# A change to a kernel

A Trainium2 kernel in Tile for eight cores. Each change is traced through the code before it is run; then its result is given, and at the end why.

## The inputs

From the reference program:

~~~python
kernel_name = 'mk_cond_seq_d2_seqx_r8_b1f871'
~~~

The reference program's inputs, by name, type and shape, before any split over the cores:

~~~text
x: bfloat16 [2, 512, 128]
cond_1024: bfloat16 [2, 128]
L0_cond_norm1_w: bfloat16 [128]
L0_cond_film1_w: bfloat16 [128, 256]
L0_cond_film1_b: bfloat16 [256]
L0_cond_q_w: bfloat16 [128, 128]
L0_cond_q_b: bfloat16 [128]
L0_cond_k_w: bfloat16 [128, 128]
L0_cond_k_b: bfloat16 [128]
L0_cond_v_w: bfloat16 [128, 128]
L0_cond_v_b: bfloat16 [128]
L0_cond_proj_w: bfloat16 [128, 128]
L0_cond_proj_b: bfloat16 [128]
L0_cond_norm2_w: bfloat16 [128]
L0_cond_film2_w: bfloat16 [128, 256]
L0_cond_film2_b: bfloat16 [256]
L0_cond_mlp_w1: bfloat16 [128, 512]
L0_cond_mlp_b1: bfloat16 [512]
L0_cond_mlp_w2: bfloat16 [512, 128]
L0_cond_mlp_b2: bfloat16 [128]
L1_cond_W_ada: bfloat16 [128, 128]
L1_cond_b_ada: bfloat16 [128]
L1_cond_ln1_g: bfloat16 [128]
L1_cond_ln1_b: bfloat16 [128]
L1_cond_Wqkv: bfloat16 [3072, 128]
L1_cond_qn_g: bfloat16 [64]
L1_cond_qn_b: bfloat16 [64]
L1_cond_kn_g: bfloat16 [64]
L1_cond_kn_b: bfloat16 [64]
L1_cond_Wout: bfloat16 [128, 1024]
L1_cond_mlp_g: bfloat16 [128]
L1_cond_mlp_b: bfloat16 [128]
L1_cond_Wgate: bfloat16 [8, 128]
L1_cond_fc1s: bfloat16 [8, 512, 128]
L1_cond_b1s: bfloat16 [8, 512]
L1_cond_fc2s: bfloat16 [8, 128, 512]
L1_cond_b2s: bfloat16 [8, 128]
~~~

## The kernel

This version passes the check below.

~~~python
import contextlib
from concourse import mybir
import concourse.bass as bass
from concourse.masks import make_identity
F32 = mybir.dt.float32
F16 = mybir.dt.float16
BF = mybir.dt.bfloat16
AF = mybir.ActivationFunctionType
ALU = mybir.AluOpType
AX = mybir.AxisListType
ENG = mybir.EngineType
GROUPS = [list(range(8))]
NLE = "natural_log_exp_and_others"
SAFE = 72.0
def input_shard_spec():
    return {
        "x": ("core_a", None, None),
        "cond_1024": ("core_a", None),
        "L1_cond_Wout": (None, ("core_b", "hbm")),
        "L1_cond_fc1s": (("core_a", "core_b", "hbm"), None, None),
        "L1_cond_fc2s": (("core_a", "core_b", "hbm"), None, None),
    }
def all_gather(tc, every, mine):
    with tc.collective(replica_groups=GROUPS, shared_outs=[every[:]], sems=1) as cc:
        (recv,) = cc.sems
        inc = cc.remote_dma_broadcast_einops(every[:], mine[:], remote_sem=recv, repeat="R p f -> S p R f")
        cc.wait_inc(recv, inc, acquire=[every[:]])
def all_to_all(tc, got, give):
    with tc.collective(replica_groups=GROUPS, shared_outs=[got[:]], sems=1) as cc:
        (recv,) = cc.sems
        inc = cc.remote_dma_broadcast_einops(got[:], give[:], remote_sem=recv, rearrange="R P S F -> S P R F")
        cc.wait_inc(recv, inc, acquire=[got[:]])
def kernel(tc, ins, outs):
    with tc.manual_schedule(engines={ENG.Activation, ENG.PE, ENG.DVE}):
        body(tc, ins, outs)
def body(tc, ins, outs):
    nc = tc.nc
    out = outs[0]
    I0 = lambda n: ins["L0_cond_" + n]
    I1 = lambda n: ins["L1_cond_" + n]
    V, S, T, G, SP = nc.vector, nc.scalar, nc.tensor, nc.gpsimd, nc.sync
    r1 = lambda ap, n=1: ap.rearrange("(a d) -> a d", a=n)
    with contextlib.ExitStack() as stack:
        sb = stack.enter_context(tc.sbuf_pool(name="sb", bufs=1))
        pw = stack.enter_context(tc.psum_pool(name="pw", bufs=1))
        def tl(shape, dt, name):
            return sb.tile(shape, dt, name=name)
        def scratch(shape, dt=F32):
            return pw.tile(list(shape), dt, name="w", tag="w", bufs=1)
        S.preload_act_table_set(NLE)
        wz = tl([128, 512], BF, "wz")
        V.memset(wz[:], 0.0)
        def warm(n, cols=512, alloc=scratch):
            w = alloc([128, 512])
            for _ in range(n):
                T.matmul(w[:, 0:cols], lhsT=wz[:, 0:128], rhs=wz[:, 0:cols], start=True, stop=True)
        ld = lambda o, i: SP.dma_start(out=o, in_=i)
        lg = lambda o, i: G.dma_start(out=o, in_=i)
        xall = tl([128, 4, 128], BF, "xall")
        vA = tl([4, 128], BF, "vA")
        vB0 = tl([2, 128], BF, "vB0")
        vB = tl([7, 128], BF, "vB")
        vC = tl([8, 128], BF, "vC")
        f1w = tl([128, 256], BF, "f1w")
        f2w = tl([128, 256], BF, "f2w")
        qkvw = tl([128, 3, 128], BF, "qkvw")
        projw = tl([128, 128], BF, "projw")
        projb = tl([1, 128], BF, "projb")
        w1b = tl([128, 512], BF, "w1b")
        w2b = tl([128, 4, 128], BF, "w2b")
        mlpb2 = tl([1, 128], BF, "mlpb2")
        fc1 = tl([128, 4, 128], BF, "fc1")
        fc2 = tl([128, 512], BF, "fc2")
        wq3 = tl([128, 3, 2, 128], BF, "wq3")
        wout = tl([128, 2, 128], BF, "wout")
        wada = tl([128, 128], BF, "wada")
        wgate = tl([8, 128], BF, "wgate")
        b1t = tl([128, 8, 128], BF, "b1t")
        b1r = tl([128, 128], BF, "b1r")
        b2row = tl([128, 1024], BF, "b2row")
        idf = tl([128, 128], F32, "idf")
        make_identity(nc, idf[:])
        ld(xall[:], ins["x"][0].rearrange("(p b) d -> p b d", b=4))
        lg(vA[3:4, :], ins["cond_1024"][:, :])
        ld(f1w[:], I0("film1_w")[:, :])
        ld(vA[0:1, :], r1(I0("norm1_w")))
        ld(vA[1:3, :], r1(I0("film1_b"), 2))
        ld(qkvw[:, 0, :], I0("q_w")[:, :])
        ld(qkvw[:, 1, :], I0("k_w")[:, :])
        lg(vB0[0:1, :], r1(I0("q_b")))
        lg(vB0[1:2, :], r1(I0("v_b")))
        ld(qkvw[:, 2, :], I0("v_w")[:, :])
        ld(projw[:], I0("proj_w")[:, :])
        lg(projb[:], r1(I0("proj_b")))
        ld(fc1[:], I1("fc1s")[0].rearrange("(c p) d -> p c d", p=128))
        ld(fc2[:], I1("fc2s")[0])
        ld(f2w[:], I0("film2_w")[:, :])
        ld(w1b[:], I0("mlp_w1")[:, :])
        lg(vB[0:1, :], r1(I0("norm2_w")))
        lg(vB[1:3, :], r1(I0("film2_b"), 2))
        lg(vB[3:7, :], r1(I0("mlp_b1"), 4))
        ld(w2b[:], I0("mlp_w2").rearrange("(c p) d -> p c d", p=128))
        lg(mlpb2[:], r1(I0("mlp_b2")))
        pid = SP.partition_id()
        grp = SP.snap(pid % 4)
        pv = V.partition_id()
        vgrp = V.snap(pv % 4)
        vb4 = nc.s_assert_within(V.snap((pv >> 2) * 4), 0, 4)
        pp = T.partition_id()
        pb4 = nc.s_assert_within(T.snap((pp >> 2) * 4), 0, 4)
        for c in range(3):
            ld(
                wq3[:, c, :, :],
                I1("Wqkv")[bass.ds(grp * 256 + c * 1024, 256), :].rearrange("(j p) d -> p j d", p=128),
            )
        lg(vC[0:1, :], r1(I1("b_ada")))
        lg(vC[1:2, :], r1(I1("ln1_g")))
        lg(vC[2:3, :], r1(I1("ln1_b")))
        ld(wout[:], I1("Wout")[:, :].rearrange("d (j p) -> d j p", j=2))
        ld(wada[:], I1("W_ada")[:, :])
        ld(wgate[:], I1("Wgate")[:, :])
        for i, n in enumerate(["qn_g", "qn_b", "kn_g"]):
            (lg if i == 0 else ld)(
                vC[3 + i : 4 + i, :].rearrange("a (r d) -> a r d", r=2),
                r1(I1(n)).unsqueeze(1).broadcast_to([1, 2, 64]),
            )
        ld(vC[6:7, :], r1(I1("mlp_g")))
        ld(vC[7:8, :], r1(I1("mlp_b")))
        G.memset(b1t[:], 0.0)
        G.memset(b2row[:], 0.0)
        ld(b1t[0:4], I1("b1s").rearrange("e (c p) -> c e p", c=4))
        for o, e in ((32, 3), (64, 6)):
            ld(b1r[o : o + 4, :], I1("b1s")[e].rearrange("(c p) -> c p", c=4))
        ld(b2row[0:1, :], I1("b2s").rearrange("(a e) d -> a (e d)", a=1))
        eps6 = tl([128, 1], F32, "eps6")
        V.memset(eps6[:], 1e-6)
        eps5 = tl([128, 1], F32, "eps5")
        V.memset(eps5[:], 1e-5)
        onesr = tl([1, 128], BF, "onesr")
        V.memset(onesr[:], 1.0)
        onesc = tl([128, 1], BF, "onesc")
        V.memset(onesc[:], 1.0)
        blk2 = tl([128, 2], F16, "blk2")
        V.memset(blk2[:], 0.0)
        V.memset(blk2[0:64, 0:1], 1.0)
        V.memset(blk2[64:128, 1:2], 1.0)
        idb = tl([128, 128], BF, "idb")
        V.tensor_copy(idb[:], idf[:])
        idh = tl([128, 128], F16, "idh")
        ind4 = tl([128, 4, 128], BF, "ind4")
        vp = tl([128, 4, 4, 64], F16, "vp")
        give = tl([128, 8, 136], F16, "give")
        row0 = tl([128, 128], BF, "row0")
        G.memset(row0[:], 0.0)
        G.memset(row0[0:1, :], 1.0)
        onesq = tl([128, 128], BF, "onesq")
        G.memset(onesq[:], 1.0)
        onesc2 = tl([128, 1], BF, "onesc2")
        G.memset(onesc2[:], 0.5)
        G.tensor_copy(idh[:], idf[:])
        G.memset(ind4[:], 0.0)
        for o in (0, 32, 64):
            G.tensor_copy(ind4[o : o + 4], idb[o : o + 4, o : o + 4].unsqueeze(2).broadcast_to([4, 4, 128]))
        def rsqrt(dst, src, scale, eps):
            S.activation(dst, src, AF.Ln, scale=scale, bias=eps[0 : dst.shape[0], :])
            S.activation(dst, dst, AF.Exp, scale=-0.5)
        x1 = tl([128, 128], F32, "x1")
        mine = tl([128, 128], F16, "mine")
        every = tl([128, 8, 128], F16, "every")
        eT = tl([128, 1024], BF, "eT")
        eW = tl([128, 8, 1024], BF, "eW")
        wqk = tl([128, 4, 128], F16, "wqk")
        wvh = tl([128, 2, 128], F16, "wvh")
        qg = tl([128, 2], F32, "qg")
        waT = tl([128, 136], F32, "waT")
        x1T = tl([128, 128], F32, "x1T")
        with tc.psum_pool(name="ps0", bufs=1) as ps0:
            def pt(shape=(128, 512), dt=F32):
                return ps0.tile(list(shape), dt, name="p", tag="p", bufs=7)
            warm(3)
            ss = tl([128, 5], F32, "ss")
            rs = tl([128, 5], F32, "rs")
            sqj = tl([128, 5, 128], F32, "sqj")
            xo = xall[:, bass.ds(vgrp, 1), :].rearrange("p a d -> p (a d)")
            V.scalar_tensor_tensor(sqj[:, 4, :], xo, 1.0, xo, op0=ALU.mult, op1=ALU.mult, accum_out=ss[:, 4:5])
            rsqrt(rs[:, 4:5], ss[:, 4:5], 1.0 / 128, eps6)
            xT = tl([128, 4, 128], F32, "xT")
            xtp = pt([128, 4, 128], BF)
            for b in range(4):
                T.transpose(xtp[:, b, :], xall[:, b, :], idb[:])
            for b in range(4):
                if b < 2:
                    S.activation(sqj[:, b, :], xall[:, b, :], AF.Square, accum_out=ss[:, b : b + 1])
                else:
                    V.scalar_tensor_tensor(
                        sqj[:, b, :], xall[:, b, :], 1.0, xall[:, b, :], op0=ALU.mult, op1=ALU.mult,
                        accum_out=ss[:, b : b + 1],
                    )
            rsqrt(rs[:, 0:4], ss[:, 0:4], 1.0 / 128, eps6)
            xn0 = tl([128, 128], F32, "xn0")
            V.tensor_scalar(xn0[:], xo, rs[:, 4:5], None, op0=ALU.mult)
            V.tensor_copy(xT[:], xtp[:])
            def columns(rows, n, name):
                p = pt([128, 16], BF)
                T.transpose(p[:, 0:n], rows[:], idb[0:n, 0:n])
                c = tl([128, n], F32, name)
                V.tensor_copy(c[:], p[:, 0:n])
                return c, p
            AB = tl([128, 4], F32, "AB")
            def film(j, w, nw, fb):
                fps = pt([128, 2])
                T.matmul(fps[:, 0:1], lhsT=w[:, 0:128], rhs=condb[:], start=True, stop=True)
                T.matmul(fps[:, 1:2], lhsT=w[:, 128:256], rhs=condb[:], start=True, stop=True)
                V.tensor_tensor(AB[:, 2 * j : 2 * j + 2], fps[:], fb, op=ALU.add)
                V.tensor_scalar(
                    AB[:, 2 * j : 2 * j + 1], AB[:, 2 * j : 2 * j + 1], 1.0, nw, op0=ALU.add, op1=ALU.mult
                )
            warm(4, 256)
            pA = pt([128, 16], BF)
            T.transpose(pA[:, 0:4], vA[:], idb[0:4, 0:4])
            condb = tl([128, 1], BF, "condb")
            V.tensor_copy(condb[:], pA[:, 3:4])
            cA = tl([128, 4], F32, "cA")
            V.tensor_copy(cA[:], pA[:, 0:4])
            hop = pt([128, 128])
            T.transpose(hop[:], xn0[:], idf[:])
            wps = pt([128, 2, 128], BF)
            for i in range(2):
                T.transpose(wps[:, i, :], qkvw[:, i, :], idb[:])
            wT = tl([128, 2, 128], BF, "wT")
            V.tensor_copy(wT[:], wps[:])
            pB0 = pt([128, 16], BF)
            T.transpose(pB0[:, 0:2], vB0[:], idb[0:2, 0:2])
            vcb = tl([128, 2], BF, "vcb")
            V.tensor_copy(vcb[:], pB0[:, 0:2])
            film(0, f1w, cA[:, 0:1], cA[:, 1:3])
            hTo = tl([128, 128], F32, "hTo")
            V.tensor_scalar(hTo[:], hop[:], AB[:, 0:1], AB[:, 1:2], op0=ALU.mult, op1=ALU.add)
            gps = pt([128, 128])
            T.matmul(gps[:], lhsT=wT[:, 0, :], rhs=wT[:, 1, :], start=True, stop=True)
            Gw = tl([128, 128], F32, "Gw")
            S.copy(Gw[:], gps[:])
            rrp = pt([128, 4, 128])
            for b in range(4):
                T.transpose(rrp[:, b, :], rs[:, b : b + 1].broadcast_to([128, 128]), idf[:])
            rrow = tl([128, 512], F32, "rrow")
            S.copy(rrow[:], rrp[:].rearrange("p a d -> p (a d)"))
            bqp = pt([128, 1])
            T.matmul(bqp[:], lhsT=wT[:, 1, :], rhs=vcb[:, 0:1], start=True, stop=True)
            warm(1, 256)
            qps = pt([128, 128])
            T.matmul(qps[:], lhsT=Gw[:], rhs=hTo[:], start=True, stop=True)
            bq = tl([128, 1], F32, "bq")
            V.tensor_copy(bq[:], bqp[:])
            qT = tl([128, 128], F32, "qT")
            V.tensor_scalar(qT[:], qps[:], bq[:], AB[:, 0:1], op0=ALU.add, op1=ALU.mult)
            wps2 = pt([128, 128], BF)
            T.transpose(wps2[:], qkvw[:, 2, :], idb[:])
            wvT = tl([128, 128], BF, "wvT")
            V.tensor_copy(wvT[:], wps2[:])
            warm(1, 256)
            sps = pt([128, 512])
            T.matmul(sps[:], lhsT=qT[:], rhs=xT[:].rearrange("p a d -> p (a d)"), start=True, stop=True)
            mps0 = pt([128, 128])
            T.matmul(mps0[:], lhsT=wvT[:], rhs=projw[:], start=True, stop=True)
            AM = tl([128, 2, 128], F32, "AM")
            S.activation(AM[:, 0, :], mps0[:], AF.Copy, scale=AB[:, 0:1])
            S.copy(AM[:, 1, :], mps0[:])
            sc0 = 128.0 ** -0.5
            ssb = tl([128, 512], F32, "ssb")
            mx = tl([128, 1], F32, "mx")
            V.tensor_tensor_reduce(
                out=ssb[:], in0=sps[:], in1=rrow[:], op0=ALU.mult, op1=ALU.max, scale=1.0, scalar=-3.0e38,
                accum_out=mx[:],
            )
            V.tensor_scalar(mx[:], mx[:], -sc0, None, op0=ALU.mult)
            cB, _ = columns(vB, 7, "cB")
            film(1, f2w, cB[:, 0:1], cB[:, 1:3])
            vbb = tl([128, 128], BF, "vbb")
            V.tensor_copy(vbb[:], vcb[:, 1:2].broadcast_to([128, 128]))
            Bb = tl([128, 128], F32, "Bb")
            V.tensor_copy(Bb[:], AB[:, 1:2].broadcast_to([128, 128]))
            eps_ = []
            def ept(half):
                ep = pt([128, 4, 128], BF)
                for c in range(4):
                    src = fc1[:, c, :] if half == 0 else fc2[:, c * 128 : (c + 1) * 128]
                    T.transpose(ep[:, c, :], src, idb[:])
                eps_.append(ep)
            ept(0)
            ept(1)
            up0 = pt([128, 4, 128])
            for b in range(4):
                T.matmul(up0[:, b, :], lhsT=xT[:, b, :], rhs=AM[:, 0, :], start=True, stop=True)
            p0 = tl([128, 4, 128], F32, "p0")
            den0 = tl([128, 1], F32, "den0")
            S.activation(p0[:].rearrange("p a d -> p (a d)"), ssb[:], AF.Exp, scale=sc0, bias=mx[:], accum_out=den0[:])
            w1f = tl([128, 512], F32, "w1f")
            G.tensor_copy(w1f[:], w1b[:])
            w2f = tl([128, 4, 128], F32, "w2f")
            G.tensor_copy(w2f[:], w2b[:])
            V.tensor_copy(eT[:, 0:512], eps_[0][:].rearrange("p a d -> p (a d)"))
            U = tl([128, 4, 128], F32, "U")
            S.copy(U[:].rearrange("p a d -> p (a d)"), up0[:].rearrange("p a d -> p (a d)"))
            pps = [pt([128, 2, 128]), pt([128, 2, 128])]
            pT = tl([128, 4, 128], F32, "pT")
            for b in range(4):
                T.transpose(pps[b % 2][:, b // 2, :], p0[:, b, :], idf[:])
            for b in range(4):
                if b % 2 == 0:
                    V.tensor_scalar(pT[:, b, :], pps[0][:, b // 2, :], rs[:, b : b + 1], None, op0=ALU.mult)
                else:
                    S.activation(pT[:, b, :], pps[1][:, b // 2, :], AF.Copy, scale=rs[:, b : b + 1])
            V.tensor_copy(eT[:, 512:1024], eps_[1][:].rearrange("p a d -> p (a d)"))
            all_gather(tc, eW, eT)
            rd0 = tl([128, 1], F32, "rd0")
            V.reciprocal(rd0[:], den0[:])
            sil = tl([128, 1], F32, "sil")
            S.activation(sil[:], cA[:, 3:4], AF.Exp, scale=-1.0)
            cps = pt([128, 128])
            T.matmul(cps[:], lhsT=vbb[:], rhs=projw[:], start=True, stop=False)
            T.matmul(cps[:], lhsT=onesr[:], rhs=projb[:], start=False, stop=False)
            T.matmul(cps[:], lhsT=Bb[:], rhs=AM[:, 1, :], start=False, stop=True)
            xc = tl([128, 128], F32, "xc")
            V.tensor_tensor(xc[:], xo, cps[:], op=ALU.add)
            ops = pt([128, 128])
            for b in range(4):
                T.matmul(ops[:], lhsT=pT[:, b, :], rhs=U[:, b, :], start=(b == 0), stop=(b == 3))
            x1a = tl([128, 128], F32, "x1a")
            V.scalar_tensor_tensor(x1a[:], ops[:], rd0[:], xc[:], op0=ALU.mult, op1=ALU.add)
            ss2 = tl([128, 1], F32, "ss2")
            V.scalar_tensor_tensor(sqj[:, 0, :], x1a[:], 1.0, x1a[:], op0=ALU.mult, op1=ALU.mult, accum_out=ss2[:])
            wqp = pt([128, 4, 128], BF)
            for c in range(2):
                for j in range(2):
                    T.transpose(wqp[:, 2 * c + j, :], wq3[:, c, j, :], idb[:])
            wqf = tl([128, 8, 64], F32, "wqf")
            V.tensor_copy(wqf[:], wqp[:].rearrange("p a (h d) -> p (a h) d", d=64))
            rsqrt(ss2[:], ss2[:], 1.0 / 128, eps6)
            S.preload_act_table(AF.Gelu)
            wvp = pt([128, 2, 128], BF)
            for j in range(2):
                T.transpose(wvp[:, j, :], wq3[:, 2, j, :], idb[:])
            S.copy(wvh[:], wvp[:])
            xn2 = tl([128, 128], F32, "xn2")
            V.tensor_scalar(xn2[:], x1a[:], ss2[:], None, op0=ALU.mult)
            warm(1, 256)
            misc = pt([128, 544], BF)
            T.transpose(misc[:, 0:128], wada[:], idb[:])
            T.transpose(misc[:, 128:136], wgate[:], idb[0:8, 0:8])
            for j in range(2):
                T.transpose(misc[:, 256 + 128 * j : 384 + 128 * j], wout[:, j, :], idb[:])
            xp = pt([128, 128])
            T.matmul(xp[:], lhsT=idf[:], rhs=x1a[:], start=True, stop=False)
            T.matmul(xp[:], lhsT=onesr[:], rhs=mlpb2[:], start=False, stop=False)
            warm(2, 256)
            h2p = pt([128, 128])
            T.transpose(h2p[:], xn2[:], idf[:])
            h2T = tl([128, 128], F32, "h2T")
            V.tensor_scalar(h2T[:], h2p[:], AB[:, 2:3], AB[:, 3:4], op0=ALU.mult, op1=ALU.add)
            V.tensor_scalar(sil[:], sil[:], 1.0, None, op0=ALU.add)
            V.reciprocal(sil[:], sil[:])
            V.tensor_tensor(sil[:], sil[:], cA[:, 3:4], op=ALU.mult)
            V.tensor_copy(waT[:], misc[:, 0:136])
            woT = tl([128, 2, 136], F16, "woT")
            V.tensor_copy(woT[:, :, 0:128], misc[:, 256:512].rearrange("p (j d) -> p j d", j=2))
            wgb = tl([128, 8], BF, "wgb")
            V.tensor_copy(wgb[:], misc[:, 128:136])
            wsum = tl([128, 8], F32, "wsum")
            V.reduce_sum(wsum[:], wqf[:], axis=AX.X)
            V.tensor_scalar(wsum[:], wsum[:], 1.0 / 64, None, op0=ALU.mult)
            warm(3, 256)
            uT = tl([128, 4, 128], F32, "uT")
            upA = []
            for c in range(4):
                upA.append(pt([128, 128]))
                T.matmul(upA[c][:], lhsT=w1f[:, c * 128 : (c + 1) * 128], rhs=h2T[:], start=True, stop=True)
            for c in range(4):
                S.activation(uT[:, c, :], upA[c][:], AF.Gelu, bias=cB[:, 3 + c : 4 + c])
            S.preload_act_table_set(NLE)
            for c in range(4):
                T.matmul(xp[:], lhsT=uT[:, c, :], rhs=w2f[:, c, :], start=False, stop=(c == 3))
            shp = pt([128, 24])
            T.matmul(shp[:, 0:1], lhsT=waT[:, 0:128], rhs=sil[:], start=True, stop=True)
            for j in range(2):
                T.matmul(shp[:, 8 + 8 * j : 16 + 8 * j], lhsT=wout[:, j, :], rhs=wgb[:], start=True, stop=True)
            st1 = tl([128, 6], F32, "st1")
            mv1 = tl([128, 2], F32, "mv1")
            V.bn_stats(st1[:], xp[:])
            V.bn_aggr(mv1[:], st1[:])
            cCp = pt([128, 8], BF)
            T.transpose(cCp[:], vC[:], idb[0:8, 0:8])
            cC = tl([128, 8], F32, "cC")
            V.tensor_copy(cC[:], cCp[:])
            rsqrt(mv1[:, 1:2], mv1[:, 1:2], 1.0, eps5)
            def layer_norm(xn, x, nm):
                st = tl([128, 6], F32, "st" + nm)
                mv = tl([128, 2], F32, "mv" + nm)
                V.bn_stats(st[:], x)
                V.bn_aggr(mv[:], st[:])
                rsqrt(mv[:, 1:2], mv[:, 1:2], 1.0, eps5)
                V.tensor_scalar(xn[:], x, mv[:, 0:1], mv[:, 1:2], op0=ALU.subtract, op1=ALU.mult)
            lnb = tl([128, 1], F32, "lnb")
            V.scalar_tensor_tensor(lnb[:], shp[:, 0:1], cC[:, 0:1], cC[:, 2:3], op0=ALU.add, op1=ALU.add)
            xn3 = tl([128, 128], F32, "xn3")
            V.tensor_scalar(xn3[:], xp[:], mv1[:, 0:1], mv1[:, 1:2], op0=ALU.subtract, op1=ALU.mult)
            warm(44, 64)
            h3p = pt([128, 128])
            T.transpose(h3p[:], xn3[:], idf[:])
            warm(6, 256)
            V.tensor_scalar(mine[:], h3p[:], cC[:, 1:2], lnb[:], op0=ALU.mult, op1=ALU.add)
            V.tensor_copy(x1[:], xp[:])
            all_gather(tc, every, mine)
            G.memset(give[:], 0.0)
            V.tensor_copy(woT[:, :, 128:136], shp[:, 8:24].rearrange("p (j d) -> p j d", j=2))
            V.tensor_tensor(
                wqk[:].rearrange("p a (h d) -> p (a h) d", d=64),
                wqf[:],
                wsum[:].unsqueeze(2).broadcast_to([128, 8, 64]),
                op=ALU.subtract,
            )
            x1p = pt([128, 128])
            T.transpose(x1p[:], x1[:], idf[:])
            V.tensor_copy(x1T[:], x1p[:])
            V.tensor_scalar(qg[:], cC[:, 3:5], cC[:, 5:6], 0.125, op0=ALU.mult, op1=ALU.mult)
            warm(28, 64)
        qn = tl([128, 2, 512], F16, "qn")
        kn = tl([128, 2, 512], F16, "kn")
        ps1 = stack.enter_context(tc.psum_pool(name="ps1", bufs=1))
        inner = contextlib.ExitStack()
        psq = inner.enter_context(tc.psum_pool(name="psq", bufs=1))
        if True:
            def two():
                return psS.tile([128, 2, 512], F32, name="s", tag="s", bufs=2)
            def one(shape, dt=F32):
                return ps1.tile(list(shape), dt, name="a", tag="a", bufs=3)
            hBf = every[:, bass.ds(pb4, 4), :]
            vw = scratch([128, 64])
            var = vw[:, 0:32].rearrange("p (j i b o) -> p j i b o", j=2, i=2, b=4)
            rv = tl([128, 2, 2, 4, 2], F16, "rv")
            rl = tl([128, 2, 2, 4, 2], F32, "rl")
            qks, sqs = [], []
            for j in range(2):
                qk = [one([128, 512]) if j else psq.tile([128, 512], F32, name=f"qk{i}", tag=f"qk{i}", bufs=1) for i in range(2)]
                for i in range(2):
                    T.matmul(qk[i][:], lhsT=wqk[:, 2 * i + j, :], rhs=hBf, start=True, stop=True)
                qks.append(qk)
                sqs.append(tl([128, 2, 512], F16, f"sq{j}"))
            raw = tl([128, 2, 2, 512], F16, "raw")
            q2 = tl([128, 2, 512], BF, "q2")
            okf = tl([128, 1], F32, "okf")
            okb = tl([128, 1], BF, "okb")
            oki = tl([1, 1], mybir.dt.int32, "oki")
            def variance(j, i):
                for b in range(4):
                    T.matmul(
                        var[:, j, i, b, :], lhsT=sqs[j][:, i, b * 128 : (b + 1) * 128], rhs=blk2[:],
                        start=True, stop=True,
                    )
            def rsq(c):
                S.activation(rl[c], var[c], AF.Ln, scale=1.0 / 64, bias=eps5[:])
                S.activation(rv[c], rl[c], AF.Exp, scale=-0.5)
            bcs = {}
            def spread(j, i):
                if j == 0:
                    bcs[j, i] = one([128, 4, 128], F16)[:]
                elif i == 0:
                    both = one([128, 2, 4, 128], F16)
                    bcs[1, 0], bcs[1, 1] = both[:, 0], both[:, 1]
                for b in range(4):
                    for o in range(2):
                        T.transpose(
                            bcs[j, i][64 * o : 64 * o + 64, b, :],
                            rv[:, j, i, b, o : o + 1].broadcast_to([128, 64]),
                            idh[:],
                        )
            def apply_q(j):
                r = bcs[j, 0].rearrange("p b n -> p (b n)")
                V.scalar_tensor_tensor(qn[:, j, :], raw[:, j, 0, :], qg[:, 0:1], r, op0=ALU.mult, op1=ALU.mult)
            def bias_q(j):
                V.tensor_scalar(qn[:, j, :], qn[:, j, :], qg[:, 1:2], None, op0=ALU.add)
            def apply_k(j, c):
                r = bcs[j, 1].rearrange("p b n -> p (b n)")
                V.tensor_tensor(kn[:, j, c], raw[:, j, 1, c], r[:, c], op=ALU.mult)
            pes = {}
            sps_ = {}
            def smm(j, b, n=0):
                sp_ = two()
                if n:
                    warm(n, 256, lambda s: sp_[:, 1, :])
                for o in range(2):
                    T.matmul(
                        sp_[:, o, :],
                        lhsT=kn[64 * o : 64 * o + 64, j, b * 128 : (b + 1) * 128],
                        rhs=qn[64 * o : 64 * o + 64, j, :],
                        start=True,
                        stop=True,
                    )
                sps_[j, b] = sp_
            def sexp(j, b, split=False):
                pe = sb.tile([128, 2, 512], BF, name="pe", tag="pe", bufs=8)
                if split:
                    for h in H:
                        S.activation(pe[:, :, h], sps_[j, b][:, :, h], AF.Exp)
                else:
                    S.activation(pe[:], sps_[j, b][:], AF.Exp)
                pes[j, b] = pe
            def scores(j, b):
                smm(j, b)
                sexp(j, b)
            def vproj(b, cp, alloc=None):
                hb = every[:, bass.ds(pb4 + b, 1), :].rearrange("p a d -> p (a d)")
                vpp = (alloc or one)([128, 256])
                T.matmul(vpp[:], lhsT=hb, rhs=wvh[:].rearrange("p j d -> p (j d)"), start=True, stop=True)
                cp(vp[:, b, :, :].rearrange("p h d -> p (h d)"), vpp[:])
            accs = {}
            oT = [tl([128, 512], F16, f"oT{j}") for j in range(2)]
            rd = [tl([128, 512], F32, f"rd{j}") for j in range(2)]
            H = [slice(0, 256), slice(256, 512)]
            def values(j, b, halves=(0, 1)):
                for hf in halves:
                    for o in range(2):
                        T.matmul(
                            accs[j, hf][64 * o : 64 * o + 64, 0, :],
                            lhsT=vp[:, b, 2 * j + o, :],
                            rhs=pes[j, b][:, o, H[hf]],
                            start=(b == 0), stop=False,
                        )
            def dens(j, p, halves=(0, 1), last=False):
                for hf in halves:
                    for o in range(2):
                        T.matmul(
                            accs[j, hf][64 * o : 64 * o + 64, 1, :], lhsT=onesq[:, 0:64], rhs=p[:, o, H[hf]],
                            start=False, stop=last,
                        )
            pairs = {}
            def pair(j, a, eng):
                p = tl([128, 2, 512], BF, f"pr{j}{a}")
                eng.tensor_tensor(p[:], pes[j, a][:], pes[j, a + 1][:], op=ALU.add)
                pairs[j, a] = p
            def norm(j, hf, act=False):
                a = accs[j, hf]
                if act:
                    S.activation(rd[j][:, H[hf]], rd[j][:, H[hf]], AF.Exp, scale=-1.0)
                else:
                    V.reciprocal(rd[j][:, H[hf]], a[:, 1, :])
                V.tensor_tensor(oT[j][:, H[hf]], a[:, 0, :], rd[j][:, H[hf]], op=ALU.mult)
            def log(j, hf):
                S.activation(rd[j][:, H[hf]], accs[j, hf][:, 1, :], AF.Ln)
            def project(pr, j, hf):
                for k in range(2):
                    c = 128 * (2 * hf + k)
                    T.matmul(
                        pr[hf][:, k, :], lhsT=oT[j][:, c : c + 128], rhs=woT[:, j, :],
                        start=(j == 0 and k == 0), stop=(j == 1 and k == 1),
                    )
            def psv(shape):
                return psq.tile(list(shape), F32, name="v0")
            def spare(shape):
                return psq.tile(list(shape), F32, name="qk1", tag="qk1", bufs=1)
            LO, HI, ALL = slice(0, 128), slice(128, 512), slice(0, 512)
            J0Q, J0K, J1 = (slice(None), 0, 0), (slice(None), 0, 1), (slice(None), 1)
            S.activation(sqs[0][:, 0, :], qks[0][0][:], AF.Square)
            V.tensor_copy(raw[:, 0, 1, :], qks[0][1][:])
            V.tensor_tensor(sqs[0][:, 1, :], raw[:, 0, 1, :], raw[:, 0, 1, :], op=ALU.mult)
            V.tensor_copy(raw[:, 0, 0, :], qks[0][0][:])
            variance(0, 0)
            S.copy(raw[:, 1, 0, :], qks[1][0][:])
            rsq(J0Q)
            vproj(0, S.copy, psv)
            warm(2, 256, spare)
            variance(0, 1)
            spread(0, 0)
            rsq(J0K)
            warm(2, 256, spare)
            S.copy(raw[:, 1, 1, :], qks[1][1][:])
            spread(0, 1)
            apply_q(0)
            apply_k(0, LO)
            bias_q(0)
            vproj(1, S.copy)
            warm(2, 256, spare)
            inner.close()
            psS = inner.enter_context(tc.psum_pool(name="psS", bufs=1))
            smm(0, 0)
            sexp(0, 0)
            apply_k(0, HI)
            for i in range(2):
                V.tensor_tensor(sqs[1][:, i, :], raw[:, 1, i, :], raw[:, 1, i, :], op=ALU.mult)
            smm(0, 1)
            vproj(2, V.tensor_copy)
            for i in range(2):
                variance(1, i)
            rsq(J1)
            vproj(3, V.tensor_copy)
            sexp(0, 1)
            smm(0, 2)
            spread(1, 0)
            spread(1, 1)
            sexp(0, 2)
            G.tensor_tensor(q2[:, 0, :], qn[:, 0, :], qn[:, 0, :], op=ALU.mult)
            apply_q(1)
            bias_q(1)
            apply_k(1, LO)
            V.tensor_tensor(q2[:, 1, :], qn[:, 1, :], qn[:, 1, :], op=ALU.mult)
            apply_k(1, HI)
            smm(0, 3)
            sexp(0, 3)
            for hf in range(2):
                accs[0, hf] = one([128, 2, 256])
            accs[1, 0] = one([128, 2, 256])
            values(0, 0)
            values(0, 1)
            smm(1, 0)
            sexp(1, 0)
            pair(0, 0, V)
            for j in range(2):
                for b in range(4):
                    T.matmul(
                        vw[:, 32 + 8 * j + 2 * b : 34 + 8 * j + 2 * b], lhsT=q2[:, j, b * 128 : (b + 1) * 128],
                        rhs=blk2[:], start=True, stop=True,
                    )
            V.reduce_max(okf[:], vw[:, 32:48], axis=AX.X)
            V.tensor_scalar(okb[:], okf[:], SAFE * SAFE / 64.0, None, op0=ALU.is_le)
            pair(0, 2, V)
            values(0, 2)
            smm(1, 1)
            sexp(1, 1)
            T.matmul(vw[0:1, 48:49], lhsT=okb[:], rhs=onesc[:], start=True, stop=True)
            V.tensor_copy(oki[:], vw[0:1, 48:49])
            values(0, 3)
            smm(1, 2)
            sexp(1, 2)
            dens(0, pairs[0, 0])
            dens(0, pairs[0, 2], last=True)
            smm(1, 3)
            sexp(1, 3, True)
            pair(1, 0, V)
            accs[1, 1] = scratch([128, 2, 256])
            for b in range(3):
                values(1, b)
            safe = nc.values_load(oki[:], engines=[ENG.PE, ENG.Activation, ENG.DVE], min_val=0, max_val=128)
            norm(0, 0)
            dens(1, pairs[1, 0])
            dens(1, pes[1, 2])
            for hf in range(2):
                values(1, 3, (hf,))
                dens(1, pes[1, 3], (hf,), True)
            log(0, 1)
            norm(0, 1, True)
            log(1, 0)
            log(1, 1)
            pr = [one([128, 2, 136]), one([128, 2, 136])]
            for hf in range(2):
                project(pr, 0, hf)
            warm(8, 128, lambda s: two()[:, 0, :])
            norm(1, 0, True)
            project(pr, 1, 0)
            norm(1, 1, True)
            warm(6, 128, one)
            project(pr, 1, 1)
            warm(3, 256, one)
            for hf in range(2):
                V.tensor_copy(give[:, bass.ds(vb4 + 2 * hf, 2), :], pr[hf][:])
            inner.close()
        with tc.If(safe != 128):
            for h in range(4):
                j, o = h // 2, h % 2
                for nb in range(4):
                    xs = one([128, 512], F32)
                    T.matmul(
                        xs[:], lhsT=qn[64 * o : 64 * o + 64, j, nb * 128 : (nb + 1) * 128],
                        rhs=kn[64 * o : 64 * o + 64, j, :], start=True, stop=True,
                    )
                    xm = sb.tile([128, 1], F32, name="xm", tag="xm", bufs=2)
                    V.reduce_max(xm[:], xs[:], axis=AX.X, negate=True)
                    xe = sb.tile([128, 4, 128], BF, name="xe", tag="xe", bufs=2)
                    xr = sb.tile([128, 1], F32, name="xr", tag="xr", bufs=2)
                    S.activation(xe[:].rearrange("p b m -> p (b m)"), xs[:], AF.Exp, bias=xm[:], accum_out=xr[:])
                    V.reciprocal(xr[:], xr[:])
                    V.tensor_scalar(xe[:], xe[:], xr[:], None, op0=ALU.mult)
                    xt = one([128, 4, 128], BF)
                    for b in range(4):
                        T.transpose(xt[:, b, :], xe[:, b, :], idb[:])
                    xp_ = sb.tile([128, 4, 128], BF, name="xp_", tag="xp_", bufs=2)
                    V.tensor_copy(xp_[:], xt[:])
                    xo_ = one([128, 128], F32)
                    for b in range(4):
                        T.matmul(
                            xo_[64 * o : 64 * o + 64, :], lhsT=vp[:, b, h, :], rhs=xp_[:, b, :],
                            start=(b == 0), stop=(b == 3),
                        )
                    V.tensor_copy(oT[j][64 * o : 64 * o + 64, nb * 128 : (nb + 1) * 128], xo_[64 * o : 64 * o + 64, :])
            px = [one([128, 2, 136]), one([128, 2, 136])]
            for hf in range(2):
                for j in range(2):
                    project(px, j, hf)
                for c in (0, 4):
                    V.tensor_copy(give[:, c + 2 * hf : c + 2 * hf + 2, :], px[hf][:])
        got = tl([128, 8, 136], F16, "got")
        all_to_all(tc, got, give)
        if True:
            ps2 = stack.enter_context(tc.psum_pool(name="ps2", bufs=1))
            tkp = one([128, 128])
            grow = [one([128, 4, 128]), one([128, 4, 128])]
            lp = scratch([128, 8])
            yp = [ps2.tile([128, 4, 128], F32, name=f"yp{k}") for k in range(2)]
            for k in range(2):
                T.matmul(
                    yp[k][:].rearrange("p a d -> p (a d)"),
                    lhsT=row0[:],
                    rhs=b2row[:, 512 * k : 512 * k + 512],
                    start=True,
                    stop=False,
                )
            fps = {}
            def fill(e):
                if e in (2, 3, 6, 7):
                    fps[e] = one([128, 4, 128])
                else:
                    fps[e] = ps2.tile([128, 4, 128], F32, name="f", tag="f", bufs=2)
                o = {2: 0, 3: 32, 6: 64}.get(e)
                w, i = (b1t[:, e, :], ind4[:]) if o is None else ((b1r[:] if o else b1t[:, 2, :])[o : o + 4], ind4[o : o + 4])
                T.matmul(
                    fps[e][:].rearrange("p a d -> p (a d)"), lhsT=w, rhs=i.rearrange("p a d -> p (a d)"),
                    start=True, stop=False,
                )
            T.matmul(tkp[:], lhsT=x1T[:], rhs=idf[:], start=True, stop=False)
            T.matmul(lp[:], lhsT=x1T[:], rhs=waT[:, 128:136], start=True, stop=False)
            for r in range(8):
                T.matmul(lp[:], lhsT=idh[:], rhs=got[:, r, 128:136], start=False, stop=(r == 7))
            for r in range(8):
                T.matmul(tkp[:], lhsT=idh[:], rhs=got[:, r, 0:128], start=False, stop=(r == 7))
            fill(0)
            fill(1)
            warm(3, 256, lambda s: grow[1][:].rearrange("p a d -> p (a d)"))
            st2 = tl([128, 6], F32, "st2")
            mv2 = tl([128, 2], F32, "mv2")
            lm = tl([128, 1], F32, "lm")
            V.reduce_max(lm[:], lp[:], axis=AX.X, negate=True)
            ge = tl([128, 8], F32, "ge")
            gs = tl([128, 1], F32, "gs")
            S.activation(ge[:], lp[:], AF.Exp, bias=lm[:], accum_out=gs[:])
            V.bn_stats(st2[:], tkp[:])
            gate = tl([128, 8], F32, "gate")
            V.reciprocal(gs[:], gs[:])
            V.tensor_scalar(gate[:], ge[:], gs[:], None, op0=ALU.mult)
            V.bn_aggr(mv2[:], st2[:])
            gall = tl([128, 8, 8], F32, "gall")
            all_gather(tc, gall, gate)
            rsqrt(mv2[:, 1:2], mv2[:, 1:2], 1.0, eps5)
            S.preload_act_table(AF.Gelu_apprx_tanh)
            tok = tl([128, 128], F32, "tok")
            V.tensor_copy(tok[:], tkp[:])
            xn4 = tl([128, 128], F32, "xn4")
            V.tensor_scalar(xn4[:], tkp[:], mv2[:, 0:1], mv2[:, 1:2], op0=ALU.subtract, op1=ALU.mult)
            gT = tl([128, 128], BF, "gT")
            gp = scratch([128, 128])
            def rows(es):
                for e in es:
                    T.transpose(grow[e // 4][:, e % 4, :], gate[:, e : e + 1].broadcast_to([128, 128]), idf[:])
            rows(range(4))
            T.transpose(gp[:], xn4[:], idf[:])
            gsb = tl([128, 8, 128], F32, "gsb")
            V.tensor_copy(gsb[:, 0, :], grow[0][:, 0, :])
            V.tensor_scalar(gT[:], gp[:], cC[:, 6:7], cC[:, 7:8], op0=ALU.mult, op1=ALU.add)
            rows(range(4, 8))
            S.copy(gsb[:, 1:4, :], grow[0][:, 1:4, :])
            S.copy(gsb[:, 4:8, :], grow[1][:])
            cms = [tl([128, 8, 128], BF, f"cm{e}") for e in range(8)]
            on_act = lambda e, r: (r == 6 and e >= 4) or (r == 5 and e == 7)
            on_pool = lambda e, r: r == 7 or (r == 6 and e < 4)
            def compare(e, a=0, n=6):
                V.tensor_tensor(
                    cms[e][:, a:n, :], gsb[:, e, :].unsqueeze(1).broadcast_to([128, n - a, 128]),
                    gall[:, a:n, e : e + 1].broadcast_to([128, n - a, 128]), op=ALU.is_lt,
                )
            for e in range(6):
                compare(e)
            for e in range(8):
                G.tensor_scalar(cms[e][:, 7, :], gsb[:, e, :], gall[:, 7, e : e + 1], None, op0=ALU.is_lt)
                if on_pool(e, 6):
                    G.tensor_scalar(cms[e][:, 6, :], gsb[:, e, :], gall[:, 6, e : e + 1], None, op0=ALU.is_lt)
            hds = {}
            def up(e):
                fp = fps[e]
                for c in range(4):
                    T.matmul(fp[:, c, :], lhsT=eW[:, e, c * 128 : (c + 1) * 128], rhs=gT[:], start=False, stop=(c == 3))
                hd = sb.tile([128, 4, 128], BF, name="hd", tag="hd", bufs=8)
                S.activation(hd[:], fp[:], AF.Gelu_apprx_tanh)
                hds[e] = hd
            def down(e):
                for c in range(4):
                    T.matmul(
                        yp[e // 4][:, e % 4, :], lhsT=hds[e][:, c, :], rhs=eW[:, e, 512 + c * 128 : 512 + (c + 1) * 128],
                        start=False, stop=(c == 3 and e % 4 == 3),
                    )
            cnt = scratch([128, 8])
            cnts = {e: cnt for e in (0, 1, 2, 3, 7)}
            def sign(e):
                for r in range(8):
                    if e < 8 and on_act(e, r):
                        S.activation(cms[e][:, r, :], gsb[:, e, :], AF.Sign, scale=-1.0, bias=gall[:, r, e : e + 1])
            def count(e):
                cnt = cnts[e]
                for r in (7, 6, 5, 0, 1, 2, 3, 4):
                    half = on_act(e, r)
                    T.matmul(
                        cnt[:, e : e + 1], lhsT=cms[e][:, r, :], rhs=(onesc2 if half else onesc)[:],
                        start=(e in (0, 4, 6, 7) and r == 7), stop=(e in (3, 5, 6, 7) and r == 4),
                    )
                    if half:
                        T.matmul(cnt[:, e : e + 1], lhsT=onesq[:], rhs=onesc2[:], start=False, stop=False)
            wm = tl([128, 8], F32, "wm")
            z = tl([128, 7, 128], BF, "z")
            def weigh(a, b):
                V.scalar_tensor_tensor(wm[:, a:b], cnts[a][:, a:b], 127.75, gate[:, a:b], op0=ALU.is_lt, op1=ALU.mult)
            def scaled(es):
                for e in es:
                    S.activation(z[:, e, :], yp[e // 4][:, e % 4, :], AF.Copy, scale=wm[:, e : e + 1])
            def merge(es):
                for e in es:
                    T.matmul(fo[:], lhsT=idb[:], rhs=z[:, e, :], start=(e == 0), stop=(e == 5))
            up(0)
            up(1)
            for e in (2, 3, 6):
                fill(e)
            up(2)
            up(3)
            fill(4)
            up(4)
            sign(4)
            fill(5)
            up(5)
            down(0)
            sign(5)
            fill(7)
            up(6)
            down(1)
            fo = one([128, 128])
            sign(6)
            count(0)
            down(2)
            up(7)
            down(3)
            count(1)
            count(2)
            down(4)
            sign(7)
            count(3)
            down(5)
            down(6)
            compare(6, 0, 3)
            weigh(0, 4)
            compare(6, 3, 6)
            cnts[4] = cnts[5] = ps2.tile([128, 8], F32, name="f", tag="f", bufs=2)
            cnts[6] = ps2.tile([128, 8], F32, name="f", tag="f", bufs=2)
            count(4)
            count(5)
            down(7)
            compare(7, 0, 2)
            weigh(4, 6)
            scaled(range(6))
            count(6)
            merge((0, 1))
            compare(7, 2, 5)
            weigh(6, 7)
            t1 = tl([128, 128], F32, "t1")
            V.scalar_tensor_tensor(t1[:], yp[1][:, 2, :], wm[:, 6:7], tok[:], op0=ALU.mult, op1=ALU.add)
            merge((2, 3))
            merge((4, 5))
            count(7)
            V.tensor_tensor(t1[:], t1[:], fo[:], op=ALU.add)
            weigh(7, 8)
            fin = tl([128, 128], BF, "fin")
            V.scalar_tensor_tensor(fin[:], yp[1][:, 3, :], wm[:, 7:8], t1[:], op0=ALU.mult, op1=ALU.add)
            fall = tl([128, 8, 128], BF, "fall")
            all_gather(tc, fall, fin)
            SP.dma_start(
                out=out.rearrange("a (p b) d -> p a b d", b=4), in_=fall[:].rearrange("p (a b) d -> p a b d", a=2)
            )
~~~

## The check

Each version is built for the chip and then run in the instruction-level simulator with its race detector on. The run must end, and the outputs must be finite and agree with the reference within bounds. A version can fail by a data race, a semaphore race, a deadlock, NaN or inf, wrong values, a read of memory that it has not written, or a refusal by the build. The simulator fills memory that was never written with NaN and refuses most reads of bytes that still belong to an earlier tile. Tile gives a tile its slot at its first write; tiles of one tag take their slots in the order in which the code first writes them, while other ready work may be reordered; a deadlock over slots is found when the kernel is built. The race detector takes semaphore waits and drains, with what follows from them, as order. Queue order serves between TensorE's matmuls and transposes, except in the row-tile case below; on another engine it does not order a compute instruction's write after an earlier compute instruction's read, whatever the distance. It also counts as data races, when nothing orders them, two engines on one PSUM bank and 32-partition quadrant, reads included; two matmuls from different row tiles of one tiling mode into one bank and quadrant; and two Pool instructions in which different Q7 cores both read or both write the same 16 partitions, the cores being counted from each operand's start partition. A wait on an engine's compute instruction covers its earlier compute instructions. Most reads of SBUF or PSUM bytes last written under another tensor's name are refused, padding included.

## Change 1, to the kernel above

~~~diff
--- before.py
+++ after.py
@@ -744,14 +744,14 @@
             V.bn_stats(st2[:], tkp[:])
             gate = tl([128, 8], F32, "gate")
             V.reciprocal(gs[:], gs[:])
+            V.bn_aggr(mv2[:], st2[:])
             V.tensor_scalar(gate[:], ge[:], gs[:], None, op0=ALU.mult)
-            V.bn_aggr(mv2[:], st2[:])
+            tok = tl([128, 128], F32, "tok")
+            V.tensor_copy(tok[:], tkp[:])
             gall = tl([128, 8, 8], F32, "gall")
             all_gather(tc, gall, gate)
             rsqrt(mv2[:, 1:2], mv2[:, 1:2], 1.0, eps5)
             S.preload_act_table(AF.Gelu_apprx_tanh)
-            tok = tl([128, 128], F32, "tok")
-            V.tensor_copy(tok[:], tkp[:])
             xn4 = tl([128, 128], F32, "xn4")
             V.tensor_scalar(xn4[:], tkp[:], mv2[:, 0:1], mv2[:, 1:2], op0=ALU.subtract, op1=ALU.mult)
             gT = tl([128, 128], BF, "gT")
@@ -766,21 +766,23 @@
             V.tensor_scalar(gT[:], gp[:], cC[:, 6:7], cC[:, 7:8], op0=ALU.mult, op1=ALU.add)
             rows(range(4, 8))
             S.copy(gsb[:, 1:4, :], grow[0][:, 1:4, :])
-            S.copy(gsb[:, 4:8, :], grow[1][:])
             cms = [tl([128, 8, 128], BF, f"cm{e}") for e in range(8)]
-            on_act = lambda e, r: (r == 6 and e >= 4) or (r == 5 and e == 7)
-            on_pool = lambda e, r: r == 7 or (r == 6 and e < 4)
+            on_act = lambda e, r: (r == 6 and e >= 5) or (r == 5 and e == 7)
+            on_pool = lambda e, r: r == 7 or (r == 6 and e < 5)
             def compare(e, a=0, n=6):
                 V.tensor_tensor(
                     cms[e][:, a:n, :], gsb[:, e, :].unsqueeze(1).broadcast_to([128, n - a, 128]),
                     gall[:, a:n, e : e + 1].broadcast_to([128, n - a, 128]), op=ALU.is_lt,
                 )
-            for e in range(6):
-                compare(e)
-            for e in range(8):
-                G.tensor_scalar(cms[e][:, 7, :], gsb[:, e, :], gall[:, 7, e : e + 1], None, op0=ALU.is_lt)
-                if on_pool(e, 6):
-                    G.tensor_scalar(cms[e][:, 6, :], gsb[:, e, :], gall[:, 6, e : e + 1], None, op0=ALU.is_lt)
+            def compares(es):
+                for e in es:
+                    if e < 6:
+                        compare(e)
+                for e in es:
+                    G.tensor_scalar(cms[e][:, 7, :], gsb[:, e, :], gall[:, 7, e : e + 1], None, op0=ALU.is_lt)
+                    if on_pool(e, 6):
+                        G.tensor_scalar(cms[e][:, 6, :], gsb[:, e, :], gall[:, 6, e : e + 1], None, op0=ALU.is_lt)
+            compares(range(4))
             hds = {}
             def up(e):
                 fp = fps[e]
@@ -823,6 +825,8 @@
                     T.matmul(fo[:], lhsT=idb[:], rhs=z[:, e, :], start=(e == 0), stop=(e == 5))
             up(0)
             up(1)
+            S.copy(gsb[:, 4:8, :], grow[1][:])
+            compares(range(4, 8))
             for e in (2, 3, 6):
                 fill(e)
             up(2)
~~~

### Trace

1. Hunks in order.
   - `V.bn_aggr(mv2[:], st2[:])` moves above the `gate` multiply. It touches `st2`, `mv2`.
   - `tok` and `V.tensor_copy(tok[:], tkp[:])` move ahead of `all_gather(tc, gall, gate)`. They touch the `tkp` bank (tag "a").
   - `S.copy(gsb[:, 4:8, :], grow[1][:])` moves from before the compares to after `up(1)`. It touches `gsb` and the `grow[1]` bank (tag "a").
   - `on_act`/`on_pool` change: pair e=4, r=6 goes from ACT to Pool. It touches `cms[4][:, 6, :]`, `sign(4)`, `count(4)`.
   - The compare loops become `compares(es)`, called with `range(4)` at the old place and `range(4, 8)` after the moved copy.

2. First hunk. The multiply reads `ge` and `gs`, and `gs` is written by `V.reciprocal` just above. DVE completion on the same engine is not assured by queue order alone, but these are tracked tile accesses outside any critical section, so the waits are generated. Every producer still comes before its consumer in the code.

3. `tok` copy. Is `tkp` finished there? The last matmul is r=7 with `stop=(r == 7)`, issued before `bn_stats`. The copy has that same producer. Other accesses to this bank at the time: `bn_stats`, the copy and `xn4`, all DVE. The transposes into `grow` and the warm matmuls go to other "a" slots, which are other banks. `tok` has a name of its own in `sb`; its first reader is the `t1` `scalar_tensor_tensor` much later. The collective reads `gate` only, so the extra DVE work before it has no part in the handshake.

4. Coverage of `cms`, by hand.
   - e=0: DVE rows 0–5, Pool rows 7 and 6 (6 < 7, `e < 5`). Eight rows.
   - e=3: same.
   - e=4: DVE `compare(4)` rows 0–5; Pool row 7, then `on_pool(4, 6)` is true, row 6. `on_act(4, 6)` is false, so `sign(4)` issues nothing. Eight rows, none twice.
   - e=5: DVE 0–5, Pool 7, `sign(5)` row 6.
   - e=6: `compare(6, 0, 3)` and `compare(6, 3, 6)`, Pool 7, ACT 6.
   - e=7: DVE 0–1 and 2–4, ACT 5 and 6, Pool 7.
   No row is left unwritten, and the `if e < 6` inside `compares` keeps 6 and 7 out of the full DVE compare as before.

5. `count(4)` arithmetic. `half = on_act(4, r)` is now false for all r, so `rhs` is `onesc` (1.0) and the `onesq`/`onesc2` correction (128 × 0.5 = 64) is skipped. Formerly row 6 gave sum(sign)/2 + 64. Both count the entries with `gsb < gall`; they differ only by 0.5 at ties, and the threshold 127.75 lies between 127.5 and 128. Is the accumulation start lost? `start` falls on r=7 for e=4, the first of the order `(7, 6, 5, 0, ...)`, and `stop` on e=5, r=4. Neither depended on `half`. The first matmul clears the bank's bits; column 5 then overwrites on its first write, since its bit is clear, and accumulates afterwards.

6. Reads of `gsb`. `compares(range(4))` reads rows 0–3: row 0 from `V.tensor_copy(gsb[:, 0, :], ...)`, rows 1–3 from `S.copy(gsb[:, 1:4, :], ...)`, both above. Does anything read rows 4–7 before the moved copy? `up(0)` and `up(1)` read `fps`, `eW`, `gT`, `hd` only. `compares(range(4, 8))`, all `sign` calls, `compare(6, ...)` and `compare(7, ...)` come after it. The source `grow[1]` was filled by `rows(range(4, 8))`, still ahead. So no NaN read arises.

7. Slots of tag "a" (3). First writes in order: `tkp`, `grow[1]` (through the warm matmuls), `grow[0]`, then `fps[2]`, `fps[3]`, `fps[6]`, `fps[7]`, `fo`. All three slots are held until `tkp`'s last read (`xn4`), `grow[0]`'s last read (ACT rows 1–3) and `grow[1]`'s last read (the moved copy). `for e in (2, 3, 6): fill(e)` follows the moved copy in code, so every release is written before the tile that needs it. Can PE and ACT block each other? ACT queue: copy 1:4, Gelu(0), Gelu(1), copy 4:8, Gelu(2). PE queue: rows 4–7, up(0), up(1), fill 2, 3, 6, up(2). Gelu(0) waits for up(0), whose bank `fps[0]` was filled long before and whose `gT` DVE wrote before any compare. Copy 4:8 waits for PE's rows 4–7, already behind. At most, some `fill` waits for copy 4:8, which waits only for up(1). No cycle.

8. Could dependency tracking on `gsb` add a cycle, if ACT's write of rows 4–7 were held for the earlier reads of rows 0–3 by DVE and Pool? Those reads need `gall`, which needs `gate` from every core. `gate` is computed before any of this work and needs no ACT instruction after Exp. Even in that coarse case the chain ends; the rows are disjoint bytes in any case.

9. Tag "f" (2): `fps[0]`, `fps[1]`, `fps[4]`, `fps[5]`, then `cnts[4]`, `cnts[6]`. `fill(4)` needs Gelu(0)'s read done and `fill(5)` needs Gelu(1)'s; both precede or ignore the moved copy. The DVE queue has compares 4 and 5 behind copy 4:8, while `weigh` and `compare(6, ...)` follow later, and nothing on PE before `count` needs DVE.

10. Bank sharing of the moved copy. While ACT reads `grow[1]`, PE's up(0), up(1) write "f" banks and its fills write other "a" banks until release. DVE compares touch SBUF only. The Trainium skill's PSUM page makes a bank × quadrant shared by two engines an error, reads included; no second engine enters this bank without the slot wait.

11. Pool. The added `cms[4][:, 6, :]` instruction has SBUF operands starting at partition 0 over 128 partitions, as its neighbours have, so core k stays on its own 16 partitions, the mapping the Trainium skill's GPSIMD page gives. The operand form (fp32 in, `[128,1]` fp32 scalar, BF out) equals that for e<4. ACT's copy is legal from PSUM to SBUF in fp32. No new space is taken.

12. Weighing. The riskiest new access is the late `S.copy(gsb[:, 4:8, :], grow[1][:])` against the "a" slots and the row 4–7 readers. It is closed by its place before `compares(range(4, 8))` and `for e in (2, 3, 6)`. No fault was found; the version is expected to pass.

Verdict before the run: it passes the check (chance of passing: 94 in 100).

### Result

The version passed the check.

## Why change 1 passed

A near version read memory that it had not written, or went out of bounds:

~~~text
concourse.bass_interp.WorkerFailure: Worker process crashed during simulation: 1 (exit code 1), 2 (exit code 1), 3 (exit code 1), 4 (exit code 1), 5 (exit code 1), 6 (exit code 1), 7 (exit code 1), 8 (exit code 1)
Worker 1 raised RuntimeError: Attempt to read data for sbuf tensor gsb_1332 (id: 199) accessed memory that's uninitialized
(The other workers' errors are in this exception's `raised`, and on stderr.)
~~~

From that version to this one:

~~~diff
--- before.py
+++ after.py
@@ -775,10 +775,13 @@
                     gall[:, a:n, e : e + 1].broadcast_to([128, n - a, 128]), op=ALU.is_lt,
                 )
-            for e in range(6):
-                compare(e)
-            for e in range(8):
-                G.tensor_scalar(cms[e][:, 7, :], gsb[:, e, :], gall[:, 7, e : e + 1], None, op0=ALU.is_lt)
-                if on_pool(e, 6):
-                    G.tensor_scalar(cms[e][:, 6, :], gsb[:, e, :], gall[:, 6, e : e + 1], None, op0=ALU.is_lt)
+            def compares(es):
+                for e in es:
+                    if e < 6:
+                        compare(e)
+                for e in es:
+                    G.tensor_scalar(cms[e][:, 7, :], gsb[:, e, :], gall[:, 7, e : e + 1], None, op0=ALU.is_lt)
+                    if on_pool(e, 6):
+                        G.tensor_scalar(cms[e][:, 6, :], gsb[:, e, :], gall[:, 6, e : e + 1], None, op0=ALU.is_lt)
+            compares(range(4))
             hds = {}
             def up(e):
@@ -824,4 +827,5 @@
             up(1)
             S.copy(gsb[:, 4:8, :], grow[1][:])
+            compares(range(4, 8))
             for e in (2, 3, 6):
                 fill(e)
~~~

The easiest place to break is the late `S.copy(gsb[:, 4:8, :], grow[1][:])`. Dependencies follow the order of the code, so a read of `gsb` rows 4–7 written above that copy has no earlier writer to wait for.

What keeps it right is the split. `compares(range(4))` stands above `up(0)` and reads only rows 0–3, written by `V.tensor_copy(gsb[:, 0, :], ...)` and `S.copy(gsb[:, 1:4, :], ...)`. `compares(range(4, 8))` stands directly below the moved copy. The `sign` calls and the split compares of experts 6 and 7 come later still.

The near version had the same late copy but kept `for e in range(6): compare(e)` and the Pool loop `for e in range(8)` above it. Those read rows 4 and 5 on DVE and rows 4–7 on Pool before any write. The message says that `gsb_1332` "accessed memory that's uninitialized". It names no instruction; `compare(4)` or the Pool compare of expert 4 is likely. The deciding rule, that a compare on DVE or Pool may not read never-written memory, comes from the stated check and the message.

The other risks close too: for expert 4, `on_pool` covers row 6 when `on_act` drops it, and the copy precedes the fills that reuse the tag "a" slots.

On a chip. No chip run of this version is shown, and a pass in the simulator leaves that open.

The trace in hindsight. The forecast was right. Step 6 decided it: it asked whether anything reads rows 4–7 before the moved copy and listed the readers, which is exactly the near version's fault. Step 4's row coverage and step 5's count recount correctly: 127.5 < 127.75 < 128.

Step 9 is false in "nothing on PE before `count` needs DVE": `up(0)` reads `gT`, which DVE writes by `V.tensor_scalar(gT[:], gp[:], ...)`. That write precedes every compare, as step 7 says, so the absence of a cycle stands.

Step 10 is false in having `up(0)` and `up(1)` write while ACT reads `grow[1]`: the moved copy stands behind the Gelu of `up(1)` in ACT's queue, so both have finished by then, as step 7 implies. The conclusion about the bank stands. Step 6 lists `hd` among what `up` reads, though `up` writes it, which changes nothing about `gsb`.

The pass settles, for the build and simulator, the slot doubts of steps 7 and 9 and the bank doubt of step 10.

To carry over. When a copy that fills part of a tile is moved later, list every reader of those rows on every engine, loops included, and check that each stands below the copy in the code.
